# A change to a kernel

A Trainium2 kernel in raw Bass. Each change is traced through the code before it is run; then its result is given, and at the end why.

## The inputs

From the reference program:

~~~python
kernel_name = 'mk_perceiver_d2_seqx_r2_e4c3b0'
~~~

The reference program's inputs, by name, type and shape:

~~~text
x: float32 [1, 512, 512]
ctx_1024: float32 [1, 8192, 512]
mask_BxS2_bk0: bool [1, 8192]
mask_Bx1xSxS2_ik1: int32 [1, 1, 512, 8192]
L0_xattn_Wq: float32 [512, 512]
L0_xattn_bq: float32 [512]
L0_xattn_Wkv: float32 [1024, 512]
L0_xattn_bkv: float32 [1024]
L0_xattn_qn_w: float32 [32]
L0_xattn_qn_b: float32 [32]
L0_xattn_kn_w: float32 [32]
L0_xattn_kn_b: float32 [32]
L0_xattn_Wo: float32 [512, 512]
L0_xattn_bo: float32 [512]
L0_attn_w_qkv: float32 [512, 1536]
L0_attn_b_qkv: float32 [1536]
L0_attn_w_out: float32 [512, 512]
L0_attn_b_out: float32 [512]
L0_ffn_router: float32 [512, 8]
L0_ffn_W1: float32 [8, 512, 2048]
L0_ffn_W2: float32 [8, 2048, 512]
L1_xattn_Wq: float32 [512, 512]
L1_xattn_bq: float32 [512]
L1_xattn_Wk: float32 [512, 512]
L1_xattn_bk: float32 [512]
L1_xattn_Wv: float32 [512, 512]
L1_xattn_bv: float32 [512]
L1_xattn_Wo: float32 [512, 512]
L1_xattn_bo: float32 [512]
L1_attn_cantor_coords: float32 [1024]
L1_attn_Wq: float32 [512, 512]
L1_attn_Wk: float32 [512, 512]
L1_attn_Wv: float32 [512, 512]
L1_attn_Wo: float32 [512, 512]
L1_attn_bo: float32 [512]
L1_ffn_Wg: float32 [512, 8]
L1_ffn_W1: float32 [8, 512, 1024]
L1_ffn_W2: float32 [8, 1024, 512]
~~~

## The kernel

This version passes the check below. Parts that the changes do not touch are left out, as marked.

~~~python
from contextlib import ExitStack
import numpy as np
import concourse.bass as bass
from concourse import mybir
F32 = mybir.dt.float32
BF16 = mybir.dt.bfloat16
I32 = mybir.dt.int32
U8 = mybir.dt.uint8
ALU = mybir.AluOpType
ACT = mybir.ActivationFunctionType
AX = mybir.AxisListType
P = 128
D = 512
T = 512
NQ = T // P
DC = D // P
H = 16
HD = D // H
# ... lines 19 to 21 left out
NB = S2 // KB
KT_ = KB // P
E = 8
NR = 15
# ... lines 26 to 33 left out
C_N0, C_L0, C_N1, C_L1, C_NR, C_E, C_M = 0, 1, 32, 33, 64, 65, 81
def consts():
# ... lines 36 to 42 left out
    c = {"ident": np.eye(P), "group_mean": (p[:, None] // HD == p[None, :] // HD) / HD,
         "before": (p[:, None] < p[None, :]) * 1.0, "upto": (p[:, None] <= p[None, :]) * 1.0,
         "ones": np.ones((P, P)), "ramp": np.tile(p[None, :], (P, 1)) * 1.0,
# ... lines 46 to 66 left out
    for _ in range(3):
# ... lines 68 to 70 left out
class Attention:
    def __init__(self, name, wq, wk, wv, wo, bo, fixed=None, count=None, norm=False, row_mask=False,
                 keys_begun=False, lists=None):
# ... lines 74 to 78 left out
        self.keys_begun = keys_begun
# ... lines 80 to 95 left out
def wait_alone(eng, sem, value):
    eng.wait_ge(sem, value)
    eng.sem_inc(UNWAITED[0], 1)
def raised(nc, m, loops, further={}):
    fresh, m.fresh = m.fresh, []
    if not loops:
        return 0
    for j, sem in enumerate(fresh):
        (nc.gpsimd, nc.sync, nc.vector)[j % 3].sem_inc(sem, 1 + further.get(sem, 0))
    nc.all_engine_barrier()
    return 1
# ... lines 107 to 124 left out
def active_blocks(nc, m, tag, count):
    weights_loaded = m.sem(tag + "_wk")
    steps_done, products_done, loaded = m.sem(tag + "_dve"), m.sem(tag + "_pe"), m.sem(tag + "_loaded")
    F, POS, LST = m.small[0:NB, 80:81], m.small[0:NB, 82:83], m.small[0:NB, 84:84 + NB]
    with nc.Block() as block:
        @block.sync
        def _(sp):
            sp.dma_start(m.CON[:, :, :], m.d["consts"].rearrange("p (k n) -> p k n", n=P)).then_inc(loaded, 16)
            sp.dma_start(m.KMW[0:NB, :], m.d["keymask"]).then_inc(loaded, 16)
            sp.wait_ge(loaded, 32)
            for t, src in ((m.VT[:, :, :], m.d["vectors"].rearrange("p (v c) -> p v c", c=4)),
                           (m.X[:, :, :], m.d["x"].rearrange("(t p) d -> p t d", p=P))):
                sp.dma_start(t, src).then_inc(loaded, 16)
            sp.dma_start(m.WK[:, :, :], m.d["L0x_wk"].rearrange("(c p) n -> p c n", p=P)).then_inc(weights_loaded, 16)
            sp.wait_ge(loaded, 64)
        @block.vector
        def _(dve):
            v = nc.vector
            v.memset(m.CTL[:, :], 0).then_inc(steps_done, 1)
            v.memset(m.MINUS1[:, :], -1.0).then_inc(steps_done, 1)
            dve.wait_ge(loaded, 32)
            v.tensor_copy(m.IDB[:, :], m.ident[:, :]).then_inc(steps_done, 1)
            v.tensor_reduce(F, m.KM[0:NB, 0:KB], AX.X, ALU.max).then_inc(steps_done, 1)
            v.memset(m.ONEB[:, :], 1.0).then_inc(steps_done, 1)
            v.tensor_copy(m.PICK[:, :], m.pick.to_broadcast([P, P])).then_inc(steps_done, 1)
            dve.wait_ge(steps_done, 6)
            v.tensor_scalar(F, F, 0.0, None, ALU.is_gt).then_inc(steps_done, 1)
            dve.wait_ge(products_done, 1)
            v.tensor_copy(POS, m.bank[2][0:NB, 0:1]).then_inc(steps_done, 1)
            dve.wait_ge(steps_done, 8)
            v.tensor_scalar(LST, m.ramp[0:NB, 1:NB + 1], POS, F, ALU.is_equal, ALU.mult).then_inc(steps_done, 1)
            dve.wait_ge(products_done, 2)
            v.tensor_copy(m.CTL[0:1, count:count + 1 + NB], m.bank[3][0:1, 0:1 + NB]).then_inc(steps_done, 1)
            dve.wait_ge(steps_done, 10)
            dve.wait_ge(weights_loaded, 16)
            centre(dve, v, m.WK, m.small[:, 0:DC * H], steps_done, 10)
            dve.wait_ge(steps_done, 13)
        @block.tensor
        def _(pe):
            t = nc.tensor
            pe.wait_ge(loaded, 32)
            pe.wait_ge(steps_done, 7)
            t.matmul(m.bank[2][0:NB, 0:1], m.upto[0:NB, 0:NB], F, start=True, stop=True).then_inc(products_done, 1)
            pe.wait_ge(steps_done, 9)
            t.matmul(m.bank[3][0:1, 0:1], m.ones[0:NB, 0:1], F, start=True, stop=True)
            t.matmul(m.bank[3][0:1, 1:1 + NB], m.index[0:NB, 0:1], LST, start=True, stop=True).then_inc(products_done, 1)
def unmasked_blocks(nc, m, tag, unmasked, count):
    steps_done, products_done = m.sem(tag + "_dve"), m.sem(tag + "_pe")
    F, POS, LST, RF = m.small[0:NB, 80:81], m.small[0:NB, 82:83], m.small[0:NB, 84:84 + NB], m.small[:, 116:120]
# ... lines 174 to 199 left out
        def tensor(pe):
            t = nc.tensor
            pe.wait_ge(steps_done, 4)
            for q in range(NQ):
                t.matmul(m.bank[0][0:NB, 0:1], unmasked[:, q, :], m.ones[:, 0:1], start=q == 0, stop=q == NQ - 1)
            for q in range(NQ):
                t.matmul(m.bank[0][0:NB, 1 + q:2 + q], m.ones[:, 0:NB], RF[:, q:q + 1], start=False, stop=True,
                         skip_group_check=True)
            for q in range(NQ):
                last = t.matmul(m.bank[1][:, q * P:(q + 1) * P], m.RA[:, q:q + 1].to_broadcast([P, P]), m.ident[:, :],
                                start=True, stop=True)
            last.then_inc(products_done, 1)
            pe.wait_ge(steps_done, 9)
            t.matmul(m.bank[2][0:NB, 0:1], m.upto[0:NB, 0:NB], F, start=True, stop=True).then_inc(products_done, 1)
            pe.wait_ge(steps_done, 11)
            t.matmul(m.bank[3][0:1, 0:1], m.ones[0:NB, 0:1], F, start=True, stop=True)
            t.matmul(m.bank[3][0:1, 1:1 + NB], m.index[0:NB, 0:1], LST, start=True, stop=True).then_inc(products_done, 1)
    return Parts
def normalised_rows(nc, m, tag):
    steps_done, std_ready, transposed, copied = m.sem(tag + "_ln"), m.sem(tag + "_ln_sqrt"), m.sem(tag + "_ln_tr"), m.sem(tag + "_ln_xnt")
    ST, MV, SD = m.small[:, 0:24], m.small[:, 24:32], m.small[:, 32:36]
    class Parts:
        ready = copied
        @staticmethod
        def vector(dve):
            v = nc.vector
            for t in range(NQ):
                v.bn_stats(ST[:, 6 * t:6 * t + 6], m.X[:, t, :]).then_inc(steps_done, 1)
            dve.wait_ge(steps_done, 4)
            for t in range(NQ):
                v.bn_aggr(MV[:, 2 * t:2 * t + 2], ST[:, 6 * t:6 * t + 6]).then_inc(steps_done, 1)
            dve.wait_ge(steps_done, 8)
            v.tensor_scalar(SD, MV.rearrange("p (t k) -> p t k", k=2)[:, :, 1], 1e-5, None, ALU.add).then_inc(steps_done, 1)
            dve.wait_ge(std_ready, 1)
            v.reciprocal(SD, SD).then_inc(steps_done, 1)
            dve.wait_ge(steps_done, 10)
            for t in range(NQ):
                v.tensor_scalar(m.XN[:, t, :], m.X[:, t, :], MV[:, 2 * t:2 * t + 1], SD[:, t:t + 1],
                                ALU.subtract, ALU.mult).then_inc(steps_done, 1)
        @staticmethod
        def vector_copies(dve):
            v = nc.vector
            for c in (0, 2):
                dve.wait_ge(transposed, c + 1)
                v.tensor_copy(m.XNT[:, c, :], m.bank[c][:, :]).then_inc(copied, 1)
        @staticmethod
        def root(act):
            act.wait_ge(steps_done, 9)
            nc.scalar.activation(SD, SD, ACT.Sqrt).then_inc(std_ready, 1)
        @staticmethod
        def copies(act):
            for c in (1, 3):
                act.wait_ge(transposed, c + 1)
                nc.scalar.activation(m.XNT[:, c, :], m.bank[c][:, :], ACT.Copy).then_inc(copied, 1)
        @staticmethod
        def tensor(pe):
            pe.wait_ge(steps_done, 14)
            for c in range(DC):
                for t in range(NQ):
# ... lines 259 to 264 stand in the diff
    dve.wait_ge(steps_done, k + 1)
    v.tensor_scalar(MW, MW, 1.0 / HD, None, ALU.mult).then_inc(steps_done, 1)
    dve.wait_ge(steps_done, k + 2)
    v.tensor_tensor(Wg, Wg, MW.unsqueeze(2).to_broadcast([P, DC * H, HD]), ALU.subtract).then_inc(steps_done, 1)
    return k + 3
def rows(g, n=HD):
    return slice(HD * g, HD * g + n)
# ... lines 272 to 278 stand in the diff
    wq_loaded, wv_loaded = (m.sem(f"{n}_w{x}") for x in "qv")
    steps_done, centred = m.sem(n + "_dve"), m.sem(n + "_centred")
# ... lines 281 to 297 left out
    KSRC, VSRC = (m.CT, m.CTV) if dyn else (m.XNT, m.XNT)
# ... lines 299 to 312 left out
    begun = L.keys_begun
    B = raised(nc, m, dyn, {context_loaded: 16, k_projected: DC, k_read: DC, keys_final: DC} if begun else {})
# ... lines 315 to 325 left out
    with nc.Block() as block:
        @block.sync
        def _(sp):
            nb = blocks_to_do(sp, m, L)
            def load_context(j, t, sem):
                sp.dma_start(t[:, :, :], m.d["ctx"][block_of(sp, j)].rearrange("a p c k -> (a p) c k")).then_inc(sem, 16)
# ... lines 332 to 398 left out
        def _(pe):
# ... lines 400 to 513 left out
                last.then_inc(biases_read, 1)
            if not begun:
# ... lines 516 to 527 stand in the diff
                def query_variances(first):
                    pe.wait_ge(q_read, first + 2)
# ... lines 530 to 562 left out
        def _(act):
# ... lines 564 to 597 left out
            def squared_query(c):
# ... lines 599 to 601 left out
                a.activation(QF[:, c, :], m.bank[c % 2], ACT.Identity, bias=b).then_inc(q_read, 1)
            def query_roots(first):
                act.wait_ge(q_variance, first // 2 + 1)
                s = slice(HD * first, HD * (first + 2))
                a.activation(m.RSTDQ[s, :], m.bank[6 + first // 2][s, :], ACT.Sqrt, bias=m.EPS[s, :]).then_inc(q_root, 1)
# ... lines 607 to 610 left out
            if not dyn:
                act.wait_ge(steps_done, 2)
                for c in range(DC):
                    keys(0, c)
                    scaled_query(c)
# ... lines 616 to 622 stand in the diff
                for c in range(DC):
# ... lines 624 to 630 stand in the diff
                query_roots(0)
                squared_query(2)
# ... lines 633 to 684 left out
        def _(pool):
# ... lines 686 to 710 left out
        def _(dve):
# ... lines 712 to 766 left out
            if norm:
                v.memset(m.EPS[:, :], 1e-6).then_inc(steps_done, 1)
                for b in ("qn_w", "qn_b"):
                    v.tensor_scalar(m.vec(b), m.vec(b), SCALE, None, ALU.mult).then_inc(steps_done, 1)
                dve.wait_ge(biases_read, 1)
                for j, b in enumerate((L.bq, L.bk)):
                    v.tensor_tensor(m.vec(b), m.vec(b), m.bank[5][:, 4 * j:4 * j + 4], ALU.subtract).then_inc(steps_done, 1)
            elif not dyn:
                v.tensor_scalar(m.vec(L.bq), m.vec(L.bq), SCALE, None, ALU.mult).then_inc(steps_done, 1)
            else:
                v.tensor_scalar(m.RAROWS[:, :], m.RAROW[:, :], SCALE, None, ALU.mult).then_inc(steps_done, 1)
            if not dyn:
                dve.wait_ge(steps_done, 2)
                if U:
# ... lines 781 to 791 stand in the diff
                def invert_query(first):
                    dve.wait_ge(q_root, first + 2 + first // 2 + 1)
                    s = m.RSTDQ[HD * first:HD * (first + 2), :]
                    v.reciprocal(s, s).then_inc(q_inverse, 1)
                def scale_query(c):
                    dve.wait_ge(q_spread, c + 1)
                    v.tensor_tensor(QF[:, c, :], QF[:, c, :], m.bank[2 + c], ALU.mult).then_inc(q_scaled, 1)
                for half in range(2):
                    dve.wait_ge(scores_ready, B + half + 1)
                    s = m.KW[:, 2 * half:2 * half + 2, :]
                    v.tensor_tensor(s, s, m.pair[1 + half], ALU.mult).then_inc(scores_taken, 1)
# ... lines 803 to 821 left out
def shifts(nc, m, L):
    n = L.name
    steps_done, transposed, cleared, shifts_written = (m.sem(n + x) for x in ("_shift_dve", "_shift_tr", "_shift_zero", "_shift_copied"))
    R, PART = m.small[:, 0:64], m.MXB
    parts = m.NMX.rearrange("p (a w) -> p a w", w=HD)
    class Parts:
        flags = steps_done
        flags_at = 11
        ready = shifts_written
# ... lines 831 to 836 left out
        def vector(dve):
# ... lines 838 to 848 left out
            if L.row_mask:
                F = m.small[0:1, 64:64 + NB]
# ... lines 851 to 858 left out
        def scalar(act):
            for c in (1, 3):
                act.wait_ge(transposed, c + 1 + L.row_mask)
                nc.scalar.activation(m.SHIFT[:, c, :], m.bank[c], ACT.Copy).then_inc(shifts_written, 1)
        @staticmethod
        def tensor(pe):
            if L.row_mask:
                nc.tensor.matmul(m.bank[4][0:1, 0:NQ * NB], m.ones[:, 0:1], m.SUMS[:, :, :], start=True, stop=True).then_inc(transposed, 1)
            pe.wait_ge(steps_done, 10)
            for c in range(DC):
                for q in range(NQ):
                    at = (q * DC + c) * P
                    last = nc.tensor.transpose(m.bank[c][:, q * P:(q + 1) * P], m.NMX[:, at:at + P], m.ident[:, :])
                last.then_inc(transposed, 1)
    return Parts
def project_out(nc, m, L, router_loaded):
# ... lines 875 to 885 stand in the diff
            sp.dma_start(WO[:, :, :], m.d[L.wo].rearrange("(c p) n -> p c n", p=P)).then_inc(m.wo_loaded, 16)
            sp.dma_start(m.RAROWS[:, :], m.d["bo"][L.bo]).then_inc(m.wo_loaded, 16)
        @staticmethod
        def tensor(pe, sum_taken, sums, added_up, additions):
# ... lines 890 to 897 left out
            for half in HALVES:
                pe.wait_ge(inverted, 1 + (half is HALVES[1]))
                for c in range(DC):
                    for g in range(G):
                        last = t.matmul(m.bank[SPREAD[c]][rows(g), half], m.chunk_rows[rows(g), rows(c)], INV[rows(g), half],
                                        start=True, stop=True)
# ... lines 904 to 918 stand in the diff
                last.then_inc(logits_done, 1)
            pe.wait_ge(m.wo_loaded, 32)
            if router_loaded is not None:
# ... lines 922 to 926 left out
            for q in range(NQ):
# ... lines 928 to 931 left out
                last.then_inc(output_ready, 1)
# ... lines 933 to 941 stand in the diff
            pool.wait_ge(m.wo_loaded, 32)
            for q in range(NQ):
                nc.gpsimd.tensor_tensor(m.X[:, q, :], m.X[:, q, :], m.RAROWS[:, :], ALU.add).then_inc(x_added, 1)
        @staticmethod
        def scalar(act):
            a = nc.scalar
            a.activation(m.WARM[:, :], m.ones[0:1, 0:1], ACT.Sqrt)
# ... lines 949 to 965 stand in the diff
            dve.wait_ge(denominators, 1)
            for half in HALVES:
                v.reciprocal(INV[:, half], m.bank[0][:, half]).then_inc(inverted, 1)
            for c in range(DC):
                dve.wait_ge(spread, DC + c + 1)
                v.tensor_tensor(m.OACC[:, c, :], m.OACC[:, c, :], m.bank[SPREAD[c]], ALU.mult).then_inc(normalised, 1)
            dve.wait_ge(x_added, NQ)
            for q in range(NQ):
# ... lines 974 to 990 stand in the diff
def weighted_values(nc, m, L, weights):
    M = shifts(nc, m, L)
    slots_cleared, next_loaded = m.sem(L.name + "_slots"), m.sem(L.name + "_next")
# ... lines 994 to 998 left out
    steps = [(c, k) for c in range(DC) for k in range(KT_)]
    NS = len(steps)
    dyn = L.fixed is None
# ... lines 1002 to 1004 left out
    B = raised(nc, m, dyn, {product_done: NP - 1, sum_taken: NP - 1, added_up: 1})
# ... lines 1006 to 1009 left out
    with nc.Block() as block:
        @block.sync
        def _(sp):
            nb = blocks_to_do(sp, m, L)
            def load_mask(j):
                b = sp.value_load(m.CTL[0:1, (bass.ds(j + (L.count + 1), 1) if not isinstance(j, int) else slice(j + L.count + 1, j + L.count + 2))],
                                  min_val=0, max_val=NB - 1)
# ... lines 1017 to 1049 left out
        def _(pe):
# ... lines 1051 to 1128 left out
        def _(pool):
            M.gpsimd(pool)
            O.gpsimd(pool)
        @block.scalar
        def _(act):
            nb = blocks_to_do(act, m, L)
            a = nc.scalar
            def exponentials(i, s):
                c, k = steps[s]
                q0, q1 = L.queries_of[kt[k]]
                act.wait_ge(product_done, tile_free(i, s))
                act.wait_ge(sum_taken, tile_free(i, s))
                for half in range(2):
                    act.wait_ge(scores_ready, (i * NS + s) * 2 + half + 1 + B)
                    a.activation(m.PE_[:, s % NP, 2 * half:2 * half + 2, q0:q1], m.pair[(2 * s + half) % 3][:, :, q0:q1],
                                 ACT.Exp).then_inc(exp_ready, 1)
            def body(i):
                a.activation(m.WARM[:, :], m.MINUS1[0:1, :], ACT.Exp)
                for s in range(NS):
                    exponentials(i, s)
            M.scalar(act)
            over_blocks(act, L, nb, body)
            O.scalar(act)
        @block.vector
        def _(dve):
# ... lines 1154 to 1164 left out
            def body(i):
# ... lines 1166 to 1172 left out
                for s, (c, k) in enumerate(steps):
# ... lines 1174 to 1182 left out
                    else:
                        v.tensor_tensor(dst, dst, m.PE_[:, s % NP, :, q0:q1], ALU.add).then_inc(sum_taken, 1)
# ... lines 1185 to 1194 left out
            over_blocks(dve, L, nb, body)
            O.vector(dve)
# ... lines 1197 to 1215 stand in the diff
    ONE = [s[:, 32:64], s[:, 64:96]]
    T1, T2 = s[:, 96:128], s[:, 128:160]
    MM = [s[:, 160:164], s[:, 164:168]]
    IX, AA, BB = s[:, 168:172], s[:, 172:176], s[:, 176:180]
    SM = s[:, 180:212]
# ... lines 1221 to 1226 stand in the diff
        return x.unsqueeze(2).to_broadcast([P, NQ, E])
    ramp8 = m.ramp[:, 0:E].unsqueeze(1).to_broadcast([P, NQ, E])
    GW = m.GW[:, :].rearrange("p (t k) -> p t k", k=2)
    GS = m.GS[:, :].rearrange("p (t k) -> p t k", k=2)
# ... lines 1231 to 1233 left out
    XE = m.KF[:, :, :].rearrange("p c n -> p (c n)")[:, 0:DC * RS].rearrange("p (c n) -> p c n", n=RS)
    EX = m.V[:, :, :].rearrange("p c n -> p (c n)")[:, 0:8 * RS].rearrange("p (a b n) -> p a b n", a=2, b=2)
    HS = m.PB[:, :, :, :].rearrange("p a b n -> p (a b n)")[:, 0:4 * NF * RS].rearrange("p (a n) -> p a n", n=RS)
# ... lines 1237 to 1242 stand in the diff
    slots = (NR + 1) * RS
    XS, YS = (t[0:slots, :].rearrange("(r s) d -> r s d", s=RS) for t in (m.XS, m.YS))
    with nc.Block() as block:
        @block.vector
        def _(dve):
            v = nc.vector
            m.steps = 0
            def do(ins):
                m.steps += 1
                ins.then_inc(steps_done, 1)
                dve.wait_ge(steps_done, m.steps)
# ... lines 1254 to 1277 left out
            dve.wait_ge(products_done, 1)
# ... lines 1279 to 1284 left out
            def one_hot(e):
                for q in range(NQ):
                    do(v.tensor_scalar(HOT[:, e, q, :], m.wide_ramp[:, 0:RS], RK[:, E * q + e:E * q + e + 1],
                                       SM[:, E * q + e:E * q + e + 1], ALU.is_equal, ALU.mult))
            one_hot(0)
            m.mark["hot"] = m.steps
# ... lines 1291 to 1296 stand in the diff
            one_hot(1)
            m.mark["hot1"] = m.steps
            do(v.tensor_scalar(T2, RK, float(RS), None, ALU.is_ge))
# ... lines 1300 to 1312 left out
            dve.wait_ge(products_done, 3)
# ... lines 1314 to 1321 left out
            else:
                dve.wait_ge(exp_ready, 1)
                do(v.tensor_scalar(BB, AA, 1.0, None, ALU.add))
# ... lines 1325 to 1330 stand in the diff
                    for k in range(NF):
                        out = HS[:, 4 * k:4 * k + 4, :].rearrange("p (a b) n -> p a (b n)", a=2)
                        ex = EX[:, k % 2]
                        if relu2:
# ... lines 1335 to 1337 left out
                            v.tensor_tensor(out, ex, ex, ALU.mult).then_inc(hidden_copied, 1)
# ... lines 1339 to 1346 stand in the diff
                        dve.wait_ge(extra_stored, i * 16 + B)
# ... lines 1348 to 1361 stand in the diff
                sp.dma_start(W1[k], m.d[w1][e, k].rearrange("a p c n -> (a p) c n")).then_inc(w1_loaded[k], 16)
            def load_w2(e, k):
                sp.dma_start(W2[k], m.d[w2][e, k].rearrange("a p c n -> (a p) c n")).then_inc(w2_loaded[k], 16)
            for k in range(NF):
                load_w1(slice(0, 1), k)
            for k in range(NF):
# ... lines 1368 to 1374 stand in the diff
            nr = sp.value_load(m.CTL[0:1, C_NR:C_NR + 1], min_val=0, max_val=NR)
            with sp.Fori(0, NR) as i:
                with sp.If(i < nr):
                    with sp.If(i + 1 < nr):
# ... lines 1379 to 1381 left out
                            load_w1(e, k)
# ... lines 1383 to 1388 stand in the diff
            for q in range(NQ):
                for k in range(2):
                    j = 2 * q + k
# ... lines 1392 to 1398 stand in the diff
            for q in range(NQ):
                for k in range(2):
                    j = 2 * q + k
                    nc.gpsimd.indirect_dma_start(GY[:, j, :], None, m.YS[:, :],
                                                 bass.IndirectOffsetOnAxis(ap=m.GSI[:, j:j + 1], axis=0)).then_inc(gathered[j], 16)
            pool.wait_ge(gathered[2 * NQ - 1], 16)
        @block.scalar
        def _(act):
            act.wait_ge(steps_done, m.mark["exp"])
# ... lines 1408 to 1411 left out
            act.wait_ge(steps_done, m.mark["counted"])
            nr = act.value_load(m.CTL[0:1, C_NR:C_NR + 1], min_val=0, max_val=NR)
            with act.Fori(0, NR) as i:
                with act.If(i < nr):
# ... lines 1416 to 1420 left out
                    with act.If(i + 1 < nr):
                        at = nc.s_assert_within(i, 0, NR - 2, skip_runtime_bounds_check_because="inside If(i + 1 < nr)")
                        act.wait_ge(scattered, 2 * NQ * 16)
                        wait_alone(act, transposed, i + 2 + B)
# ... lines 1425 to 1445 stand in the diff
            pe.wait_ge(steps_done, m.mark["selected"])
            for q in range(NQ):
                last = t.matmul(m.bank[6][0:E, 0:1], r3(SM)[:, q, :], m.ones[:, 0:1], start=q == 0, stop=q == NQ - 1)
            t.matmul(m.bank[7][:, 0:NQ * E], m.before[:, :], SM, start=True, stop=False, skip_group_check=True)
            for b in range(NQ - 1):
                last = t.matmul(m.bank[7][:, E * (b + 1):NQ * E].rearrange("p (t e) -> p t e", e=E), m.ones[:, :],
                                r3(SM)[:, b:b + 1, :].to_broadcast([P, NQ - 1 - b, E]), start=False, stop=b == NQ - 2,
                                skip_group_check=True)
            last.then_inc(products_done, 1)
# ... lines 1455 to 1461 stand in the diff
                    for q in range(NQ):
                        last = t.matmul(out, m.XN[:, q, d * P:(d + 1) * P], HOT[:, e, q, :], start=q == 0, stop=q == NQ - 1)
                last.then_inc(transposed, 1)
            pe.wait_ge(steps_done, m.mark["hot"])
            hot_rows(0)
            pe.wait_ge(steps_done, m.mark["of_round"])
            t.matmul(m.bank[6][0:1, 0:16], m.ones[0:E, 0:1], LE, start=True, stop=True).then_inc(products_done, 1)
            def transposes(i):
                pe.wait_ge(rows_loaded, (i - 1) * (32 if XTRA else 16) + B)
                for d in range(DC):
                    out = tokens[:, d // 2, (d % 2) * RS:(d % 2) * RS + RS]
                    last = t.transpose(out[:, 0:P], ROWS[:, d * P:(d + 1) * P], m.ident[:, :])
                    if XTRA:
                        last = t.transpose(out[:, P:RS], ROWSX[:, d * P:(d + 1) * P], m.ident[0:XTRA, 0:XTRA])
                last.then_inc(transposed, 1)
            pe.wait_ge(steps_done, m.mark["counted"])
            nr = pe.value_load(m.CTL[0:1, C_NR:C_NR + 1], min_val=0, max_val=NR)
            with pe.Fori(0, NR) as i:
                with pe.If(i < nr):
                    pe.wait_ge(tokens_copied, i + 1 + B)
                    for k in range(NF):
                        pe.wait_ge(w1_loaded[k], i * 16 + 16 + B)
                        pe.wait_ge(hidden_copied, i * NF + max(0, k - 1) + B)
                        for f in range(4):
                            out = hidden[k % 2][:, f // 2, (f % 2) * RS:(f % 2) * RS + RS]
                            for d in range(DC):
                                last = t.matmul(out, W1[k][:, d, f * P:(f + 1) * P], XE[:, d, :], start=d == 0, stop=d == DC - 1)
                        last.then_inc(hidden_ready[k], 1)
                    with pe.If(i < 1):
# ... lines 1491 to 1497 stand in the diff
                    for k in range(NF):
# ... lines 1499 to 1512 left out
                        t.matmul(YXB[0:XTRA, :], m.fold[:, 0:XTRA], YX4, start=True, stop=True).then_inc(extra_summed, 1)
# ... lines 1514 to 1522 stand in the diff
        m.d = d
        m.mark = {}
        def sb(name, shape, dt=F32):
            return ctx.enter_context(nc.sbuf_tensor(name, shape, dt))
        m.open_sems, m.fresh = [], []
        def sem(name):
            m.open_sems.append(nc.alloc_semaphore(name=name))
            m.fresh.append(m.open_sems[-1])
            return m.open_sems[-1]
# ... lines 1532 to 1535 left out
        m.sem = sem
        m.X, m.XN, m.XNT = sb("X", [P, NQ, D]), sb("XN", [P, NQ, D]), sb("XNT", [P, DC, T])
        m.BIG = sb("BIG", [P, 8 * DC * KB])
        m.KF, m.CT, m.V = sb("KF", [P, DC, KB]), sb("CT", [P, DC, KB]), sb("V", [P, KT_, D])
        m.PB, m.PS = sb("PB", [P, 2, G, T]), sb("PS", [P, G, T])
        m.ACC = sb("ACC", [P, 2, DC, T])
        m.OACC, m.DACC = m.ACC[:, 0], m.ACC[:, 1]
# ... lines 1543 to 1554 left out
        m.WQ, m.WK, m.WV = (sb(x, [P, DC, D]) for x in ("WQ", "WK", "WV"))
        m.MASK = sb("MASK", [P, 2, NQ, KB])
# ... lines 1557 to 1569 left out
        m.GS, m.GW, m.GSI = sb("GS", [P, 2 * NQ]), sb("GW", [P, 2 * NQ]), sb("GSI", [P, 2 * NQ], I32)
# ... lines 1571 to 1573 left out
        m.small, m.CTL = sb("small", [P, 264]), sb("CTL", [1, C_M + NB + 1], I32)
        tiles = {k: m.CON[:, i, :] for i, k in enumerate(CONST)}
        m.ident, m.gmean, m.before, m.upto, m.ones, m.ramp, m.rows, m.chunk_cols, m.head_cols, m.head_rows, m.chunk_rows = (
            tiles[k] for k in CONST)
# ... lines 1578 to 1582 left out
        banks = ctx.enter_context(nc.psum_tensor("banks", [P, 8, 512], F32))
        m.bank = [banks[:, i, :] for i in range(8)]
# ... lines 1585 to 1587 left out
        m.XS, m.YS = (nc.dram_tensor(x, ((NR + 1) * (P + HD), D), F32, kind="Internal").ap() for x in ("x_slots", "y_slots"))
# ... lines 1589 to 1598 left out
        layer_done()
        attention(nc, m, L1x, ((m.WK, "L1a_wk"), (m.WQ, "L1a_wq")))
# ... lines 1601 to 1613 stand in the diff
    d = {"x": a["x"][0]}
    d["ctx"] = a["ctx_1024"][0].reshape(NB, KB, DC, P).transpose(0, 3, 2, 1)
# ... lines 1616 to 1656 left out
~~~

## The check

Each version is built for the chip and then run in the instruction-level simulator with its race detector on. The run must end, and the outputs must be finite and agree with the reference within bounds. A version can fail by a data race, a semaphore race, a deadlock, NaN or inf, wrong values, a read of memory that it has not written, or a refusal by the build. The simulator fills memory that was never written with NaN and refuses most reads of bytes that still belong to an earlier tile. The race detector takes semaphore waits and drains, with what follows from them, as order. Queue order serves between TensorE's matmuls and transposes, except in the row-tile case below; on another engine it does not order a compute instruction's write after an earlier compute instruction's read, whatever the distance. It also counts as data races, when nothing orders them, two engines on one PSUM bank and 32-partition quadrant, reads included; two matmuls from different row tiles of one tiling mode into one bank and quadrant; and two Pool instructions in which different Q7 cores both read or both write the same 16 partitions, the cores being counted from each operand's start partition. A wait on an engine's compute instruction covers its earlier compute instructions. Most reads of SBUF or PSUM bytes last written under another tensor's name are refused, padding included.

## Change 1, to the kernel above

~~~diff
--- before.py
+++ after.py
@@ -259,6 +259,43 @@
                     last = nc.tensor.transpose(m.bank[c][:, t * P:(t + 1) * P], m.XN[:, t, c * P:(c + 1) * P], m.ident[:, :])
                 last.then_inc(transposed, 1)
     return Parts
+def normalised_tiles(nc, m, n, turned):
+    steps_done, std_ready, transposed, copied = (m.sem(n + x) for x in ("_ln", "_ln_sqrt", "_ln_tr", "_ln_xnt"))
+    ST, MV, SD = m.small[:, 0:24], m.small[:, 24:32], m.small[:, 32:36]
+    STEPS = 5
+    class Parts:
+        ready = copied
+        @staticmethod
+        def vector(dve, q):
+            v = nc.vector
+            v.bn_stats(ST[:, 6 * q:6 * q + 6], m.X[:, q, :]).then_inc(steps_done, 1)
+            dve.wait_ge(steps_done, STEPS * q + 1)
+            v.bn_aggr(MV[:, 2 * q:2 * q + 2], ST[:, 6 * q:6 * q + 6]).then_inc(steps_done, 1)
+            dve.wait_ge(steps_done, STEPS * q + 2)
+            v.tensor_scalar(SD[:, q:q + 1], MV[:, 2 * q + 1:2 * q + 2], 1e-5, None, ALU.add).then_inc(steps_done, 1)
+            dve.wait_ge(std_ready, q + 1)
+            v.reciprocal(SD[:, q:q + 1], SD[:, q:q + 1]).then_inc(steps_done, 1)
+            dve.wait_ge(steps_done, STEPS * q + 4)
+            v.tensor_scalar(m.XN[:, q, :], m.X[:, q, :], MV[:, 2 * q:2 * q + 1], SD[:, q:q + 1],
+                            ALU.subtract, ALU.mult).then_inc(steps_done, 1)
+            if q == NQ - 1:
+                dve.wait_ge(steps_done, STEPS * NQ)
+        @staticmethod
+        def root(act, q):
+            act.wait_ge(steps_done, STEPS * q + 3)
+            nc.scalar.activation(SD[:, q:q + 1], SD[:, q:q + 1], ACT.Sqrt).then_inc(std_ready, 1)
+        @staticmethod
+        def copy(act, q):
+            act.wait_ge(transposed, q + 1)
+            nc.scalar.activation(m.XNT[:, :, q * P:(q + 1) * P], m.bank[turned[q]].rearrange("p (c n) -> p c n", n=P),
+                                 ACT.Copy).then_inc(copied, 1)
+        @staticmethod
+        def turn(pe, q):
+            pe.wait_ge(steps_done, STEPS * q + STEPS)
+            for c in range(DC):
+                last = nc.tensor.transpose(m.bank[turned[q]][:, c * P:(c + 1) * P], m.XN[:, q, c * P:(c + 1) * P], m.ident[:, :])
+            last.then_inc(transposed, 1)
+    return Parts
 def centre(dve, v, W, MW, steps_done, k):
     Wg = W[:, :, :].rearrange("p c (h f) -> p (c h) f", f=HD)
     v.tensor_reduce(MW, Wg, AX.X, ALU.add).then_inc(steps_done, 1)
@@ -272,7 +309,7 @@
 def row_maxima(nc, m, L):
     n = L.name + "_max"
     dyn, norm = L.fixed is None, L.norm
-    N = normalised_rows(nc, m, n) if dyn else None
+    N = normalised_rows(nc, m, n) if dyn and not L.keys_begun else None
     U = unmasked_blocks(nc, m, n + "_blocks", m.UNMASKED[:, :, :], L.lists) if L.lists is not None else None
     whole = dyn and not L.row_mask
     counting = norm
@@ -516,12 +553,13 @@
                 all_keys(0, range(DC))
             if norm:
                 variances(0)
-            N.tensor(pe)
             if not begun:
+                N.tensor(pe)
                 pe.wait_ge(wq_loaded, 16)
             if norm:
                 pe.wait_ge(centred, 3)
-            pe.wait_ge(N.ready, DC)
+            if not begun:
+                pe.wait_ge(N.ready, DC)
             all_queries(0)
             all_queries(1)
             if norm:
@@ -616,7 +654,8 @@
                 for kb in range(KT_):
                     values(0, kb)
                 return
-            N.root(act)
+            if not begun:
+                N.root(act)
             if norm:
                 act.wait_ge(steps_done, 6)
             if not begun:
@@ -624,7 +663,8 @@
                     keys(0, c)
             if norm:
                 key_roots(0)
-            N.copies(act)
+            if not begun:
+                N.copies(act)
             if norm:
                 squared_query(0)
                 squared_query(1)
@@ -781,11 +821,13 @@
                     U.vector(dve)
                 maxima(0, False)
                 return
-            N.vector(dve)
+            if not begun:
+                N.vector(dve)
             if norm:
                 dve.wait_ge(wq_loaded, 16)
                 centre(dve, v, m.WQ, m.small[:, 96:96 + DC * H], centred, 0)
-            N.vector_copies(dve)
+            if not begun:
+                N.vector_copies(dve)
             if norm:
                 for part in range(4):
                     invert(0, part)
@@ -875,11 +917,10 @@
     n = L.name + "_out"
     denominators, inverted, spread = (m.sem(n + x) for x in ("_den", "_inv", "_spread"))
     normalised, chunk_ready, output_ready, x_added = (m.sem(n + x) for x in ("_norm", "_biased", "_proj", "_x"))
-    steps_done, std_ready, transposed, copied = (m.sem(n + x) for x in ("_ln", "_ln_sqrt", "_ln_tr", "_ln_xnt"))
     m.wo_loaded, logits_done = m.sem(n + "_wo"), m.sem(n + "_logits")
-    ST, MV, SD = m.small[:, 0:24], m.small[:, 24:32], m.small[:, 32:36]
-    INV, SPREAD, OUT, TURNED = m.DACC[:, 0, :], (1, 2, 3, 4), (5, 6, 7, 0), (1, 2, 3, 4)
-    WO, STEPS, HALVES = m.WV, 5, (slice(0, T // 2), slice(T // 2, T))
+    INV, SPREAD, OUT = m.DACC[:, 0, :], (1, 2, 3, 4), (5, 6, 7, 0)
+    WO, HALVES = m.WV, (slice(0, T // 2), slice(T // 2, T))
+    N = normalised_tiles(nc, m, n, SPREAD)
     class Parts:
         @staticmethod
         def load_output_weights(sp):
@@ -904,15 +945,10 @@
                     last.then_inc(spread, 1)
             def project(q, c):
                 return t.matmul(m.bank[OUT[q]], m.OACC[:, c, q * P:(q + 1) * P], WO[:, c, :], start=c == 0, stop=c == DC - 1)
-            def turn(q):
-                pe.wait_ge(steps_done, STEPS * q + STEPS)
-                for c in range(DC):
-                    last = t.transpose(m.bank[TURNED[q]][:, c * P:(c + 1) * P], m.XN[:, q, c * P:(c + 1) * P], m.ident[:, :])
-                last.then_inc(transposed, 1)
             def logits(q):
                 if router_loaded is None:
                     return
-                pe.wait_ge(copied, q + 1)
+                pe.wait_ge(N.ready, q + 1)
                 for d in range(DC):
                     last = t.matmul(m.bank[OUT[0]][:, E * q:E * q + E], m.XNT[:, d, q * P:(q + 1) * P], m.WR[:, d, :],
                                     start=d == 0, stop=d == DC - 1)
@@ -933,9 +969,9 @@
                 if q > 1:
                     logits(q - 2)
                 if q:
-                    turn(q - 1)
+                    N.turn(pe, q - 1)
             logits(NQ - 2)
-            turn(NQ - 1)
+            N.turn(pe, NQ - 1)
             logits(NQ - 1)
         @staticmethod
         def gpsimd(pool):
@@ -949,17 +985,12 @@
             for c in range(DC):
                 act.wait_ge(normalised, c + 1)
                 a.activation(m.OACC[:, c, :], m.OACC[:, c, :], ACT.Identity, bias=m.vec(L.bv)[:, c:c + 1]).then_inc(chunk_ready, 1)
-            def copy(q):
-                act.wait_ge(transposed, q + 1)
-                a.activation(m.XNT[:, :, q * P:(q + 1) * P], m.bank[TURNED[q]].rearrange("p (c n) -> p c n", n=P),
-                             ACT.Copy).then_inc(copied, 1)
             for q in range(NQ):
-                act.wait_ge(steps_done, STEPS * q + 3)
-                a.activation(SD[:, q:q + 1], SD[:, q:q + 1], ACT.Sqrt).then_inc(std_ready, 1)
+                N.root(act, q)
                 if q:
-                    copy(q - 1)
-            copy(NQ - 1)
-            act.wait_ge(copied, NQ)
+                    N.copy(act, q - 1)
+            N.copy(act, NQ - 1)
+            act.wait_ge(N.ready, NQ)
         @staticmethod
         def vector(dve):
             v = nc.vector
@@ -974,17 +1005,7 @@
                 dve.wait_ge(output_ready, q + 1)
                 v.tensor_tensor(m.X[:, q, :], m.X[:, q, :], m.bank[OUT[q]], ALU.add).then_inc(x_added, 1)
                 dve.wait_ge(x_added, NQ + q + 1)
-                v.bn_stats(ST[:, 6 * q:6 * q + 6], m.X[:, q, :]).then_inc(steps_done, 1)
-                dve.wait_ge(steps_done, STEPS * q + 1)
-                v.bn_aggr(MV[:, 2 * q:2 * q + 2], ST[:, 6 * q:6 * q + 6]).then_inc(steps_done, 1)
-                dve.wait_ge(steps_done, STEPS * q + 2)
-                v.tensor_scalar(SD[:, q:q + 1], MV[:, 2 * q + 1:2 * q + 2], 1e-5, None, ALU.add).then_inc(steps_done, 1)
-                dve.wait_ge(std_ready, q + 1)
-                v.reciprocal(SD[:, q:q + 1], SD[:, q:q + 1]).then_inc(steps_done, 1)
-                dve.wait_ge(steps_done, STEPS * q + 4)
-                v.tensor_scalar(m.XN[:, q, :], m.X[:, q, :], MV[:, 2 * q:2 * q + 1], SD[:, q:q + 1],
-                                ALU.subtract, ALU.mult).then_inc(steps_done, 1)
-            dve.wait_ge(steps_done, STEPS * NQ)
+                N.vector(dve, q)
             if router_loaded is not None:
                 dve.wait_ge(logits_done, NQ)
     return Parts
@@ -1197,19 +1218,23 @@
 def attention(nc, m, L, weights):
     row_maxima(nc, m, L)
     weighted_values(nc, m, L, weights)
-def mixture(nc, m, tag, w1, w2, F, RS, probs, relu2, following=None):
+def mixture(nc, m, tag, w1, w2, F, RS, probs, relu2, following=None, out=None):
     NF = F // KB
     XTRA = RS - P
     steps_done, products_done, exp_ready = (m.sem(tag + x) for x in ("_rt_dve", "_rt_pe", "_rt_act"))
     scattered, gathered = m.sem(tag + "_scattered"), [m.sem(f"{tag}_gathered{j}") for j in range(2 * NQ)]
     next_loaded, next_keys, next_copied = (m.sem(f"{tag}_next{x}") for x in ("_loaded", "_keys", "_copied"))
+    N = normalised_tiles(nc, m, tag + "_next", (2, 3, 4, 5)) if following else None
+    shares_turned, shares_copied, last_ready, out_stored = (m.sem(tag + x) for x in ("_share_tr", "_share_in", "_last", "_out"))
     m.fresh = []
     w1_loaded, w2_loaded, hidden_ready, w2_used = ([m.sem(f"{tag}_{x}_{k}") for k in range(NF)] for x in ("w1", "w2", "h", "used"))
     rows_loaded, transposed, tokens_copied = (m.sem(tag + x) for x in ("_rows", "_tr", "_tokens"))
     activated, hidden_copied, extra_ready, extra_copied = (m.sem(tag + x) for x in ("_sigmoid", "_act", "_extra", "_extra_in"))
     extra_summed, output_copied, extra_output_copied = (m.sem(tag + x) for x in ("_folded", "_yout", "_yextra"))
     output_stored, extra_stored = m.sem(tag + "_ystored"), m.sem(tag + "_xstored")
-    B = raised(nc, m, True)
+    unstored = 16 if out is not None else 0
+    B = raised(nc, m, True, {output_stored: unstored})
+    BO = B + unstored
     x_added = m.sem(tag + "_xadd")
     s = m.small
     LG = s[:, 0:32]
@@ -1221,6 +1246,7 @@
     NE, RD, CU = s[0:E, 212:213], s[0:E, 213:214], s[0:E, 214:215]
     LE = s[0:E, 216:232]
     RK = s[:, 232:264]
+    REL, LB = T1[:, 8:16], T1[:, 16:17]
     def r3(x):
         return x.rearrange("p (t e) -> p t e", e=E)
     def bc(x):
@@ -1237,6 +1263,8 @@
     Y, YX4, YX = m.PS[:, 0, :], m.PS[:, 1, :], m.PS[0:XTRA, 2, :]
     GY = m.ACC[:, :, :, :].rearrange("p a c n -> p (a c) n")
     HOT = m.ACC[:, :, :, :].rearrange("p a c n -> p (a c n)")[:, 0:2 * NQ * RS].rearrange("p (e q n) -> p e q n", e=2, q=NQ)
+    SHARE, SHARE1, SHARES = m.PS[:, 2, :], m.PS[:, 3, 0:P], m.PS[:, 1, :]
+    KSRC, NEXT = m.MASK[:, 0], (0, 1, 6, 7)
     hidden = [m.pair[j][:, :, 0:2 * RS] for j in range(2)]
     tokens = m.pair[2][:, :, 0:2 * RS]
     YB, YXB = m.bank[6], m.bank[7]
@@ -1291,6 +1319,7 @@
             dve.wait_ge(products_done, 2)
             do(v.tensor_scalar(m.CTL[0:1, C_NR:C_NR + 1], m.bank[3][0:1, 16:17], float(E), None, ALU.add))
             m.mark["counted"] = m.steps
+            do(v.tensor_copy(LB, m.bank[3][:, 16:17]))
             do(v.tensor_scalar(CU, m.bank[3][0:E, 0:1], float(E), None, ALU.add))
             do(v.tensor_scalar(LE, m.ramp[0:E, 0:16], CU, None, ALU.is_ge))
             m.mark["of_round"] = m.steps
@@ -1325,6 +1354,26 @@
                 do(v.reciprocal(BB, BB))
                 do(v.tensor_copy(GW[:, :, 0], BB))
                 do(v.tensor_tensor(GW[:, :, 1], AA, BB, ALU.mult))
+            def shares_of_last():
+                do(v.tensor_scalar(LB, LB, float(RS), float(RS * (E - 1)), ALU.mult, ALU.add))
+                do(v.tensor_scalar(REL, m.GS[:, :], LB, None, ALU.subtract))
+                for q in range(NQ):
+                    j = 2 * q
+                    do(v.tensor_scalar(SHARE[:, q * P:(q + 1) * P], m.ramp[:, :], REL[:, j:j + 1], m.GW[:, j:j + 1],
+                                       ALU.is_equal, ALU.mult))
+                    do(v.tensor_scalar(SHARE1, m.ramp[:, :], REL[:, j + 1:j + 2], m.GW[:, j + 1:j + 2],
+                                       ALU.is_equal, ALU.mult))
+                    do(v.tensor_tensor(SHARE[:, q * P:(q + 1) * P], SHARE[:, q * P:(q + 1) * P], SHARE1, ALU.add))
+                do(v.scalar_tensor_tensor(m.GW[:, :], REL, 0.0, m.GW[:, :], ALU.is_lt, ALU.mult))
+                m.mark["shared"] = m.steps
+            def add_gathered(q):
+                for k in range(2):
+                    j = 2 * q + k
+                    dve.wait_ge(gathered[j], 16)
+                    if j:
+                        dve.wait_ge(x_added, j)
+                    v.scalar_tensor_tensor(m.X[:, q, :], GY[:, j, :], m.GW[:, j:j + 1], m.X[:, q, :],
+                                           ALU.mult, ALU.add).then_inc(x_added, 1)
             nr = dve.value_load(m.CTL[0:1, C_NR:C_NR + 1], min_val=0, max_val=NR)
             with dve.Fori(0, NR) as i:
                 with dve.If(i < nr):
@@ -1339,8 +1388,12 @@
                         else:
                             dve.wait_ge(activated, i * NF + k + 1 + B)
                             v.tensor_tensor(out, ex, hidden[k % 2], ALU.mult).then_inc(hidden_copied, 1)
-                    dve.wait_ge(transposed, i + 2 + B)
-                    v.tensor_copy(XE[:, :, :].rearrange("p (a c) n -> p a (c n)", a=2), tokens).then_inc(tokens_copied, 1)
+                    with dve.If(i + 1 < nr):
+                        wait_alone(dve, transposed, i + 2 + B)
+                        v.tensor_copy(XE[:, :, :].rearrange("p (a c) n -> p a (c n)", a=2), tokens).then_inc(tokens_copied, 1)
+                    if out is not None:
+                        with dve.If(i < 1):
+                            shares_of_last()
                     if XTRA:
                         dve.wait_ge(extra_ready, i + 1 + B)
                         v.tensor_copy(YX4, YXB).then_inc(extra_copied, 1)
@@ -1348,14 +1401,17 @@
                         dve.wait_ge(extra_summed, i + 1 + B)
                         v.tensor_copy(YX, YXB[0:XTRA, :]).then_inc(extra_output_copied, 1)
             for q in range(NQ):
-                for k in range(2):
-                    j = 2 * q + k
-                    dve.wait_ge(gathered[j], 16)
-                    if k:
-                        dve.wait_ge(x_added, j)
-                    v.scalar_tensor_tensor(m.X[:, q, :], GY[:, j, :], m.GW[:, j:j + 1], m.X[:, q, :],
-                                           ALU.mult, ALU.add).then_inc(x_added, 1)
-            dve.wait_ge(x_added, 2 * NQ)
+                add_gathered(q)
+                if following:
+                    dve.wait_ge(x_added, 2 * q + 2)
+                    N.vector(dve, q)
+            if out is not None:
+                dve.wait_ge(shares_turned, 1)
+                v.tensor_copy(SHARES, m.bank[0]).then_inc(shares_copied, 1)
+                for q in range(NQ):
+                    dve.wait_ge(last_ready, q + 1)
+                    dve.wait_ge(x_added, 2 * NQ + q)
+                    v.tensor_tensor(m.X[:, q, :], m.X[:, q, :], m.bank[2 + q], ALU.add).then_inc(x_added, 1)
         @block.sync
         def _(sp):
             def load_w1(e, k):
@@ -1368,7 +1424,7 @@
                 load_w2(slice(0, 1), k)
             if following:
                 b = bass.ds(sp.value_load(m.CTL[0:1, following.count + 1:following.count + 2], min_val=0, max_val=NB - 1), 1)
-                sp.dma_start(m.XNT[:, :, :], m.d["ctx"][b].rearrange("a p c k -> (a p) c k")).then_inc(next_loaded, 16)
+                sp.dma_start(KSRC[:, :, :], m.d["ctx"][b].rearrange("a p c k -> (a p) c k")).then_inc(next_loaded, 16)
                 for t, src in ((m.WK, following.wk), (m.WQ, following.wq), (m.WV, following.wv)):
                     sp.dma_start(t[:, :, :], m.d[src].rearrange("(c p) n -> p c n", p=P)).then_inc(next_loaded, 16)
             sp.wait_ge(steps_done, m.mark["listed"])
@@ -1383,6 +1439,11 @@
                         for k in range(NF):
                             wait_alone(sp, w2_used[k], i + 1 + B)
                             load_w2(e, k)
+            if out is not None:
+                for q in range(NQ):
+                    wait_alone(sp, x_added, 2 * NQ + q + 1)
+                    sp.dma_start(out[q * P:(q + 1) * P, :], m.X[:, q, :]).then_inc(out_stored, 16)
+                sp.wait_ge(out_stored, NQ * 16)
         @block.gpsimd
         def _(pool):
             pool.wait_ge(steps_done, m.mark["slots"])
@@ -1392,7 +1453,7 @@
                     nc.gpsimd.indirect_dma_start(m.XS[:, :], bass.IndirectOffsetOnAxis(ap=m.GSI[:, j:j + 1], axis=0),
                                                  m.XN[:, q, :], None).then_inc(scattered, 16)
             pool.wait_ge(steps_done, m.mark["listed"])
-            nr = pool.value_load(m.CTL[0:1, C_NR:C_NR + 1], min_val=0, max_val=NR)
+            nr = pool.value_load(m.CTL[0:1, C_NR:C_NR + 1], min_val=E, max_val=NR)
             if XTRA:
                 wait_alone(pool, extra_stored, nr * 16 + B)
             wait_alone(pool, output_stored, nr * 16 + B)
@@ -1425,21 +1486,31 @@
                         act.dma_start(ROWS, XS[bass.ds(at + 2, 1), 0:P, :].rearrange("a s d -> (a s) d")).then_inc(rows_loaded, 16)
                         if XTRA:
                             act.dma_start(ROWSX, XS[bass.ds(at + 2, 1), P:RS, :].rearrange("a s d -> (a s) d")).then_inc(rows_loaded, 16)
-                    act.wait_ge(output_stored, i * 16 + B)
+                    act.wait_ge(output_stored, i * 16 + BO)
                     act.wait_ge(w2_used[NF - 1], i + 1 + B)
                     nc.scalar.activation(Y, YB, ACT.Copy).then_inc(output_copied, 1)
                     wait_alone(act, output_copied, i + 1 + B)
-                    act.dma_start(YS[bass.ds(i, 1), 0:P, :].rearrange("a s d -> (a s) d"), Y).then_inc(output_stored, 16)
+                    def store():
+                        act.dma_start(YS[bass.ds(i, 1), 0:P, :].rearrange("a s d -> (a s) d"), Y).then_inc(output_stored, 16)
+                    if out is None:
+                        store()
+                    else:
+                        with act.If(i + 1 < nr):
+                            store()
                     if XTRA:
                         wait_alone(act, extra_output_copied, i + 1 + B)
                         act.dma_start(YS[bass.ds(i, 1), P:RS, :].rearrange("a s d -> (a s) d"), YX).then_inc(extra_stored, 16)
             if following:
-                act.wait_ge(tokens_copied, nr + 1 + B)
+                act.wait_ge(tokens_copied, nr + B)
                 for c in range(DC):
                     act.wait_ge(next_keys, c + 1)
-                    nc.scalar.activation(m.KF[:, c, :], m.bank[c], ACT.Identity,
+                    nc.scalar.activation(m.KF[:, c, :], m.bank[NEXT[c]], ACT.Identity,
                                          bias=m.vec(following.bk)[:, c:c + 1]).then_inc(next_copied, 1)
+                    N.root(act, c)
+                for q in range(NQ):
+                    N.copy(act, q)
                 act.wait_ge(next_copied, DC)
+                act.wait_ge(N.ready, NQ)
         @block.tensor
         def _(pe):
             t = nc.tensor
@@ -1455,7 +1526,7 @@
             pe.wait_ge(steps_done, m.mark["rounds"])
             t.matmul(m.bank[3][0:E, 0:1], m.upto[0:E, 0:E], RD, start=True, stop=True)
             t.matmul(m.bank[3][:, E:2 * E], RD.to_broadcast([E, P]), m.before[0:E, 0:E], start=True, stop=True)
-            t.matmul(m.bank[3][0:1, 16:17], RD, m.ones[0:E, 0:1], start=True, stop=True).then_inc(products_done, 1)
+            t.matmul(m.bank[3][:, 16:17], RD.to_broadcast([E, P]), m.ones[0:E, 0:1], start=True, stop=True).then_inc(products_done, 1)
             def hot_rows(e):
                 for d in range(DC):
                     out = tokens[:, d // 2, (d % 2) * RS:(d % 2) * RS + RS]
@@ -1491,7 +1562,8 @@
                         pe.wait_ge(steps_done, m.mark["hot1"])
                         hot_rows(1)
                     with pe.If(i >= 1):
-                        transposes(i + 1)
+                        with pe.If(i + 1 < nr):
+                            transposes(i + 1)
                     pe.wait_ge(output_copied, i + B)
                     if XTRA:
                         pe.wait_ge(extra_output_copied, i + B)
@@ -1514,9 +1586,22 @@
             if following:
                 pe.wait_ge(next_loaded, 64)
                 for c in range(DC):
+                    if c >= 2:
+                        pe.wait_ge(output_copied, nr + B)
+                        pe.wait_ge(extra_output_copied, nr + B)
                     for k in range(DC):
-                        last = t.matmul(m.bank[c], m.WK[:, k, c * P:(c + 1) * P], m.XNT[:, k, :], start=k == 0, stop=k == DC - 1)
+                        last = t.matmul(m.bank[NEXT[c]], m.WK[:, k, c * P:(c + 1) * P], KSRC[:, k, :], start=k == 0, stop=k == DC - 1)
                     last.then_inc(next_keys, 1)
+                for q in range(NQ):
+                    N.turn(pe, q)
+            if out is not None:
+                for q in range(NQ):
+                    last = t.transpose(m.bank[0][:, q * P:(q + 1) * P], SHARE[:, q * P:(q + 1) * P], m.ident[:, :])
+                last.then_inc(shares_turned, 1)
+                pe.wait_ge(shares_copied, 1)
+                pe.wait_ge(output_copied, nr + B)
+                for q in range(NQ):
+                    t.matmul(m.bank[2 + q], SHARES[:, q * P:(q + 1) * P], Y, start=True, stop=True).then_inc(last_ready, 1)
 def build(nc, d, out):
     with ExitStack() as ctx:
         m = Chip()
@@ -1601,13 +1686,7 @@
         layer_done()
         attention(nc, m, Attention("L1a", "L1a_wq", "L1a_wk", "L1a_wv", "L1a_wo", 3, fixed=1), ((m.WR, "L1f_router"),))
         layer_done()
-        mixture(nc, m, "L1f", "L1f_w1", "L1f_w2", 1024, P, True, True)
-        stored = m.sem("stored")
-        with nc.Block() as block:
-            @block.sync
-            def _(sp):
-                sp.dma_start(out.rearrange("(t p) d -> p t d", p=P), m.X[:, :, :]).then_inc(stored, 16)
-                sp.wait_ge(stored, 16)
+        mixture(nc, m, "L1f", "L1f_w1", "L1f_w2", 1024, P, True, True, out=out)
         layer_done()
 def laid_out(i):
     a = {k: np.asarray(v) for k, v in i.items()}
~~~

### Trace

1. Diff in order.
 - `normalised_tiles` is new: four semaphores, `m.small[:, 0:36]`, XN, XNT, and four `turned` banks.
 - `row_maxima` drops `N` when `L.keys_begun`, guarding the PE, ACT and DVE calls.
 - `project_out` uses the class with banks 1-4.
 - `mixture` gains `out`, new semaphores, `BO`, `REL`/`LB` in T1, `SHARE*` in PS, `KSRC` in MASK and `NEXT` banks 0, 1, 6, 7.
 - DVE gains `shares_of_last` and guards the tokens copy. SP stores X by tile.
 - ACT skips the last YS store when `out` is given. PE guards `transposes(i + 1)`, widens the `bank[3][:, 16:17]` product, and adds share products.
 - `build` drops the separate final store.

2. `project_out` with the shared class. Does any count move? `STEPS` is 5. For q=0 the DVE counts run 1, 2, 3, then reciprocal 4 and XN 5; ACT waits 3 and PE waits 5. For q=3 ACT waits 18, PE waits 20, and DVE ends at 20. `TURNED` equalled `SPREAD`. The semaphore names match the old ones. Same program.

3. `row_maxima` with `keys_begun`. XNT must then arrive ready. In `mixture`, ACT copies XNT for four tiles and ends with `act.wait_ge(N.ready, NQ)`, before `layer_done`. The old reader wait `pe.wait_ge(N.ready, DC)` goes with its producer, so no orphan wait remains.

4. The following path in `mixture`.
 - `tokens_copied`: one copy before the loop plus nr-1 guarded ones gives nr + B, which is what ACT now waits for.
 - Banks 6 and 7 are guarded by `output_copied` and `extra_output_copied` at nr + B.
 - Banks 0 and 1 held hidden values. DVE reads them before `hidden_copied`, which the second-stage products consume (their wait stands in left-out lines).
 - Turns use banks 2-5 after `N.vector(q)`, which follows DVE's own reads of hidden and tokens.
 - XN is overwritten after the gathers. Those follow the output stores, which follow ACT's `scattered` wait and PE's `hot_rows`, so the scatter reads are ordered.
 - ACT's `N.root(act, c)` waits on DVE, which waits on gathers that need only stores already issued. No cycle.

5. Store counting with `out`. `further` 16 and the raise of 1 start `output_stored` at 17, with B=1 and BO=17. Round 0 waits 17 and then stores, giving 33. Round 1 waits 33. Round nr-1 waits 17+16(nr-1), met by nr-1 stores. The pool waits 16nr+1, the same number. Exact.

6. The share arithmetic.
 - The product over RD broadcasts the number of extra rounds to all 128 partitions, so LB = total*RS + RS*(E-1) = (nr-1)*RS.
 - REL in 0..127 marks the last round. SHARE is [token, slot]; transposed it is [slot, token]; times Y it gives [token, d]. These are correct shapes, 512 fp32 per bank.
 - SHARE lies in PS slot 2, SHARE1 in slot 3, SHARES in slot 1, all free with XTRA=0 while Y holds slot 0.
 - PE reads SHARE after `hidden_copied` of later rounds, which DVE raises after `shares_of_last`. With nr at least 8 this is ordered.
 - Whether left-out lines 1300-1312 write T1 columns 8-16 after LB is copied cannot be seen.

7. What do the gathers read for last-round slots? `GSI` is unchanged, and the last round's YS rows are no longer stored. GW becomes 0 there, but 0 times NaN is NaN. Rows up to 128*nr are covered only if the earlier mixture, with its larger RS, wrote that far in the same `m.YS`, or if some left-out clear covers YS. At nr=8 the rows 896-1023 lie inside the earlier layer's eight rounds of more than 128 rows. At nr=12 rows 1408-1535 might not. This stays open.

8. The guarded transposes against ACT's row loads.
 - ACT still runs, under `act.If(i + 1 < nr)`, `wait_alone(act, transposed, i + 2 + B)` and then `act.dma_start(ROWS, XS[bass.ds(at + 2, 1), ...]).then_inc(rows_loaded, 16)`.
 - Round 0 loads slot block 2, consumed by `transposes(2)` at PE round 1 with a wait of 16+B.
 - At i=nr-2, ACT loads block nr, bringing `rows_loaded` to (nr-1)*16 + B.
 - Formerly PE at i=nr-1 ran `transposes(nr)`, waiting for exactly (nr-1)*16 + B. Now the inner `If(i + 1 < nr)` is false there.
 - The last wait on `rows_loaded` is thus `transposes(nr-1)`: (nr-2)*16 + B.
 - So in each mixture the final load, doubled where XTRA is nonzero, ends with no wait on its semaphore.

9. Does another wait cover that load? The later Y store is on the same issuing queue, and the pool waits for it in the same mixture. The Trainium skill's DMA page says completion is not FIFO per issuing engine. ACT's own final waits are on `next_copied` and `N.ready`. DVE's removed unconditional `transposed` wait went too. Nothing printed waits on this load's own increment.

10. Consequence. The semaphores are gathered in `m.open_sems`, and `layer_done()` runs after each mixture; its body is left out. If it clears or reuses them, the clear may be unordered with the loose increment. Separately, the next write to ROWS' bytes may be unordered with the loose write, which would be a data race, though that meets later. If the checker credits a queue's later store as covering the load, both close.

11. SP's final stores wait `x_added` at 9..12 and then `out_stored` at 64. DVE's adds follow those counts one by one. Closed.

12. Weighing. The unconsumed load in step 8 exists on every schedule and is met first, at the end of the earlier mixture. The zero-weight gather of unstored rows comes later. The forecast is a semaphore race on `rows_loaded` at the layer end, with a data race on ROWS or NaN as rivals, and a real chance that the checker accepts the later store as order.

Verdict before the run: it fails with a semaphore race (chance of passing: 37 in 100).

### Result

The version failed with a data race.

~~~text
PsumBankConflict: PSUM bank conflict (core 0): PE WRITE(banks) and the earlier Activation READ(banks) both use PSUM bank 2, partitions 0-31, and nothing orders them: the earlier instruction is Activation instruction #436 and engine PE is only synchronized with Activation instructions through #435.
Prior Instruction I-5682 : ACT Activation wait:S[L0f_next_ln_tr]>=1 out=[dt.float32@XNT_set:[[2048, 128], [512, 4], [1, 128]]] in=[dt.float32@banks_set+1024:[[4096, 128], [1, 512]], 0, 1, 0] func=ActivationFunctionType.Copy  update:S[L0f_next_ln_xnt]++1
Current Instruction I-5976 :  PE Matmult wait:S[L0f_yout]>=R[PE_tmp_5936] out=[dt.float32@banks_set+1024:[[4096, 128], [1, 512]]] in=[dt.float32@PS_set:[[2048, 128], [1, 512]], dt.float32@PS_set+512:[[2048, 128], [1, 128]]] start_tensor_calc=True stop_tensor_calc=True tile_size=(128, 128) tile_position=(0, 0)  update:S[L0f_last]++1
~~~

## Trying a fix

The message sets PE's share product, which raises `L0f_last`, against ACT's `N.copy` of bank 2, instruction #436; PE is synchronized only through #435. The `L0f` mixture has a `following`, whose tail makes that copy; the printed call with `out=out` is `L1f`'s. The new parameter `out` has the name of a local: `vector` assigns `out = HS[...]` and `tensor` assigns `out = hidden[...]`, so Python makes `out` local there and `if out is not None` is always true. The share tails therefore run in `L0f` too. A repair needs a parameter name that no body assigns; renaming it everywhere spares the locals that left-out lines likely use. Separately, step 8's last load of ROWS still has no consumer, so its guard becomes `i + 2 < nr`, matching the guarded transposes.

~~~diff
--- before.py
+++ after.py
@@ -1219,5 +1219,5 @@
     row_maxima(nc, m, L)
     weighted_values(nc, m, L, weights)
-def mixture(nc, m, tag, w1, w2, F, RS, probs, relu2, following=None, out=None):
+def mixture(nc, m, tag, w1, w2, F, RS, probs, relu2, following=None, dst_out=None):
     NF = F // KB
     XTRA = RS - P
@@ -1233,5 +1233,5 @@
     extra_summed, output_copied, extra_output_copied = (m.sem(tag + x) for x in ("_folded", "_yout", "_yextra"))
     output_stored, extra_stored = m.sem(tag + "_ystored"), m.sem(tag + "_xstored")
-    unstored = 16 if out is not None else 0
+    unstored = 16 if dst_out is not None else 0
     B = raised(nc, m, True, {output_stored: unstored})
     BO = B + unstored
@@ -1392,5 +1392,5 @@
                         wait_alone(dve, transposed, i + 2 + B)
                         v.tensor_copy(XE[:, :, :].rearrange("p (a c) n -> p a (c n)", a=2), tokens).then_inc(tokens_copied, 1)
-                    if out is not None:
+                    if dst_out is not None:
                         with dve.If(i < 1):
                             shares_of_last()
@@ -1406,5 +1406,5 @@
                     dve.wait_ge(x_added, 2 * q + 2)
                     N.vector(dve, q)
-            if out is not None:
+            if dst_out is not None:
                 dve.wait_ge(shares_turned, 1)
                 v.tensor_copy(SHARES, m.bank[0]).then_inc(shares_copied, 1)
@@ -1440,8 +1440,8 @@
                             wait_alone(sp, w2_used[k], i + 1 + B)
                             load_w2(e, k)
-            if out is not None:
+            if dst_out is not None:
                 for q in range(NQ):
                     wait_alone(sp, x_added, 2 * NQ + q + 1)
-                    sp.dma_start(out[q * P:(q + 1) * P, :], m.X[:, q, :]).then_inc(out_stored, 16)
+                    sp.dma_start(dst_out[q * P:(q + 1) * P, :], m.X[:, q, :]).then_inc(out_stored, 16)
                 sp.wait_ge(out_stored, NQ * 16)
         @block.gpsimd
@@ -1480,6 +1480,6 @@
                             act.wait_ge(hidden_copied, i * NF + max(0, k - 1) + B)
                             nc.scalar.activation(EX[:, k % 2], hidden[k % 2], ACT.Sigmoid).then_inc(activated, 1)
-                    with act.If(i + 1 < nr):
-                        at = nc.s_assert_within(i, 0, NR - 2, skip_runtime_bounds_check_because="inside If(i + 1 < nr)")
+                    with act.If(i + 2 < nr):
+                        at = nc.s_assert_within(i, 0, NR - 3, skip_runtime_bounds_check_because="inside If(i + 2 < nr)")
                         act.wait_ge(scattered, 2 * NQ * 16)
                         wait_alone(act, transposed, i + 2 + B)
@@ -1493,5 +1493,5 @@
                     def store():
                         act.dma_start(YS[bass.ds(i, 1), 0:P, :].rearrange("a s d -> (a s) d"), Y).then_inc(output_stored, 16)
-                    if out is None:
+                    if dst_out is None:
                         store()
                     else:
@@ -1595,5 +1595,5 @@
                 for q in range(NQ):
                     N.turn(pe, q)
-            if out is not None:
+            if dst_out is not None:
                 for q in range(NQ):
                     last = t.transpose(m.bank[0][:, q * P:(q + 1) * P], SHARE[:, q * P:(q + 1) * P], m.ident[:, :])
@@ -1687,5 +1687,5 @@
         attention(nc, m, Attention("L1a", "L1a_wq", "L1a_wk", "L1a_wv", "L1a_wo", 3, fixed=1), ((m.WR, "L1f_router"),))
         layer_done()
-        mixture(nc, m, "L1f", "L1f_w1", "L1f_w2", 1024, P, True, True, out=out)
+        mixture(nc, m, "L1f", "L1f_w1", "L1f_w2", 1024, P, True, True, dst_out=out)
         layer_done()
 def laid_out(i):
~~~

No body assigns `dst_out`, so `L0f` loses the share products and `L1f` keeps them. With nr at least 8, ACT issues nr - 2 loads of ROWS, and `transposes(2)` to `transposes(nr - 1)` wait for each; `scattered` is still waited for in round 0. The open risk is step 7: `L1f` gathers rows of its unstored last round with weight 0, and a row never written would give NaN. The patch is likelier than not to pass. Chance of passing: 62 in 100.

The patched version passed the check.

The pass confirms the rename; the patched version was not run on a chip. It cures the fault: `L0f` no longer issues the share work and `L1f` keeps it. The `i + 2 < nr` hunk was not tested alone; it gives up only the unread load of block nr and ACT's waits before that load. Step 7's unstored rows gave no NaN on these inputs, which proves nothing for other round counts. That left-out lines use `out` was a guess.

## Why change 1 failed

The deciding rule is one engine at a time on a PSUM bank and quadrant. It is in the check and on the Trainium skill's PSUM page, which gives collisions measured on trn2: if the two accesses overlapped on a chip, it would raise an error and the copy could read wrong data. Before the change, the printed tail of `mixture` had neither turned tiles nor share products, so no such pair arose there.

The trace in hindsight. Steps 4 and 6 missed the fault by what they took for granted. Step 6 checked the share work as if it ran only where `out` is given, "all free with XTRA=0"; step 4 checked the following path as if the share block were absent. Neither asked which `out` the nested functions read, although the assignments are printed in the same functions as the tests, while `hot_rows` and `transposes` only bind their own. With the branch taken in L0f, banks 2 to 5 are both turned banks and share banks, and no PE wait printed in `mixture` names `N.ready`.

The arithmetic in step 8 recounts correctly: the load of block nr raises `rows_loaded` to `(nr-1)*16 + B`, and the last printed wait is 16 lower (with `XTRA` nonzero each load counts 32). Step 12 was wrong that this load would be met first: the run stopped at the share product of `L0f`, and the forecast semaphore race was not the reported failure. The patched version removes that load, so its pass does not show whether the check would have objected to it. It leaves the unstored rows of step 7 as they were, and no NaN stopped its run.

To carry over. When a new parameter is tested inside nested engine functions, check whether any of them assigns that name: in such a function the test reads the local, and a branch meant for one call can be traced into every call, with its PSUM banks and waits.
